# A change to a kernel

A Trainium2 kernel in raw Bass. Each change is traced through the code before it is run; then its result is given, and at the end why.

## The inputs

The reference program's inputs, by name, type and shape:

~~~text
x: float32 [512, 512]
src: int32 [8192]
dst: int32 [8192]
edge_attr_8: float32 [8192, 8]
L0_gnn_Wq: float32 [512, 512]
L0_gnn_bq: float32 [512]
L0_gnn_Wk: float32 [512, 512]
L0_gnn_bk: float32 [512]
L0_gnn_Wv: float32 [512, 512]
L0_gnn_bv: float32 [512]
L0_gnn_Wo: float32 [512, 512]
L0_gnn_bo: float32 [512]
L0_gnn_ln1_g: float32 [512]
L0_gnn_ln1_b: float32 [512]
L0_gnn_ln2_g: float32 [512]
L0_gnn_ln2_b: float32 [512]
L0_gnn_W1: float32 [512, 1024]
L0_gnn_b1: float32 [1024]
L0_gnn_W2: float32 [1024, 512]
L0_gnn_b2: float32 [512]
L1_gnn_W_l: float32 [512, 512]
L1_gnn_b_l: float32 [512]
L1_gnn_W_r: float32 [512, 512]
L1_gnn_gamma: float32 [512]
L1_gnn_beta: float32 [512]
L2_gnn_W1: float32 [512, 1024]
L2_gnn_b1: float32 [1024]
L2_gnn_W2: float32 [1024, 512]
L2_gnn_b2: float32 [512]
L3_gnn_eps: float32 []
L3_gnn_W1: float32 [512, 512]
L3_gnn_b1: float32 [512]
L3_gnn_W2: float32 [512, 512]
L3_gnn_b2: float32 [512]
L3_gnn_gamma: float32 [512]
L3_gnn_beta: float32 [512]
~~~

## The kernel

This version passes the check below. Parts that the changes do not touch are left out, as marked.

~~~python
from collections import namedtuple
from contextlib import ExitStack
import concourse.bass as bass
from concourse import mybir
ALU = mybir.AluOpType
ACT = mybir.ActivationFunctionType
AX = mybir.AxisListType
F32 = mybir.dt.float32
F32R = mybir.dt.float32r
BF16 = mybir.dt.bfloat16
F16 = mybir.dt.float16
I32 = mybir.dt.int32
U16 = mybir.dt.uint16
P = 128
N = 512
D = 512
F = 1024
H = 8
HP = H // 2
DH = D // H
E = 8192
NT = N // P
FT = F // P
ET = E // P
BW = 14
NBK = -(-N // BW)
KW = H + 1
BROWS = BW * KW
# ... lines 29 to 31 left out
assert NT * TAKEN + NT * LEFT == N and LEFT * NT <= BW and NBK == NT * BLOCKS + 1
SLOTS = 100
GROUP = 4
NG = SLOTS // GROUP
RING = 2
ACC = 4
STAGES = 3
# ... lines 39 to 44 stand in the diff
HIGHEST = 3e38
UNITS = NT * H // 2
HELD = 8
W_SHIFT = 60.0
TINY = 1e-37
COLS = {}
for _name, _tiles in (("bq", NT), ("bk", NT), ("ln1_g", NT), ("ln1_b", NT), ("ln2_g", NT), ("ln2_b", NT),
                      ("b1_0", FT), ("b_l", NT), ("gamma1", NT), ("beta1", NT), ("b1_2", FT), ("b1_3", NT)):
    COLS[_name] = (sum(t for _, t in COLS.values()), _tiles)
N_COLS = sum(t for _, t in COLS.values())
ROWS = ("bv", "bo", "b2_0", "b2_2", "b2_3", "gamma3", "beta3")
Place = namedtuple("Place", ("full", "rounded"))
def gnn_kernel(nc, x, src, dst, bias, eps, cols, rows, wq, wk, wv, wo, w1_0, w2_0,
               wl_t, wr_t, w1_2, w2_2, w1_3t, w2_3t, out):
    ctx = ExitStack()
    with ctx:
        def sb(name, shape, dt=F32):
            return ctx.enter_context(nc.sbuf_tensor(name, shape, dt))
        def sb_rounded(name, shape):
            at = nc.sbuf_base
            assert at % 32 == 0
# ... lines 66 to 78 left out
        c1, c1_r = sb_rounded("c1", [P, NT, N])
        wide, wide_r = sb_rounded("wide", [P, FT, N])
        big, big_r = sb_rounded("big", [P, NT * KW, N])
# ... lines 82 to 86 left out
        iota_f = sb("iota_f", [P, N])
        ident_b = sb("ident_b", [P, P], BF16)
        before = sb("before", [P, P])
# ... lines 90 to 98 left out
        pairs_i = sb("pairs_i", [1, 1], I32)
        ends_u = sb("ends_u", [1, NBK + 3], U16)
        rows_u = sb("rows_u", [1, SLOTS], U16)
        rounds_i = sb("rounds_i", [1, 1], I32)
# ... lines 103 to 110 left out
        eps_c = sb("eps_c", [P, 1])
        gin_c = sb("gin_c", [P, 1])
        stats = sb("stats", [P, NT, 6])
        stats2 = sb("stats2", [P, NT, 2, 6])
        rcnt_c = sb("rcnt_c", [P, NT])
        mv = sb("mv", [P, NT, 2])
        std = sb("std", [P, NT])
# ... lines 118 to 123 stand in the diff
        steps = rcnt_sb[:, 0:1 + SLOTS]
        def both(view, full, rounded):
            return Place(view(full), view(rounded))
        late = row_bc[:, 1:, :].rearrange("p a n -> p (a n)")
        at, cuts = 0, {}
        for name, words in (("mask", SLOTS * BW), ("bias", HP * P), ("src", P), ("dst", P), ("low", P),
                            ("hot", SLOTS), ("pick", 2 * SLOTS), ("order", 2 * ET)):
# ... lines 131 to 140 left out
        idx_src = z_flat[0:ET, 0:P].bitcast(I32)
        idx_dst = z_flat[0:ET, P:2 * P].bitcast(I32)
# ... lines 143 to 149 left out
        wp = wslot_r[:, 3, :, :].rearrange("p t n -> p (t n)")[:, 0:SLOTS * 2 * KW].rearrange(
            "p (s a k) -> p s a k", a=2, k=KW)
        st_ring = c1_r[:, :, :].rearrange("p t n -> p (t n)")[:, 0:RING * GROUP * 2 * BROWS].rearrange(
            "p (g a w k) -> p g a w k", g=RING, w=BW, k=KW)
        hot_ring = wide_r[:, 0:RING * GROUP, :].rearrange("p (g s) n -> p g s n", g=RING)
        c2 = wslot[:, 0, :, :]
        by_head = big[:, :, :].rearrange("p (t k) n -> p t k n", k=KW)
        counts = by_head[:, :, H, :]
        warm = ident_b[:, :].unsqueeze(1).broadcast_to([P, N // P, P])
        no_edge = t_sb
        q_hi, q_lo, k_lo = x_sb_r, q_t_r, k_t_r
        k_hi = wslot_r[:, 0, :, :]
# ... lines 162 to 167 stand in the diff
        z_at = both(lambda a: a[:, :, :], z_sb, z_sb_r)
        t_at = both(lambda a: a[:, :, :], t_sb, t_sb_r)
        LAST_BANKS = (3, 0, 1, 2)
        FF1_BANKS = (6, 7, 4, 5, 0, 1, 2, 3)
        spare_at = both(lambda a: a[:, :, :, :].rearrange("p t h d -> p (t h d)")[:, 0:NT * D].rearrange(
            "p (t n) -> p t n", t=NT), v_sb, v_sb_r)
        t_lo = both(lambda a: a[:, 3, :, :], wslot, wslot_r)
        wide_at = both(lambda a: a[:, :, :], wide, wide_r)
        wide_lo = both(lambda a: a[:, 1:3, :, :].rearrange("p s t n -> p (s t) n"), wslot, wslot_r)
        c1_hi, c1_lo = both(lambda a: a[:, :, :], q_t, q_t_r), both(lambda a: a[:, :, :], k_t, k_t_r)
        c2_hi = t_lo
        c2_lo = both(lambda a: a[:, 0, :, :], wslot, wslot_r)
        def unit(n):
            return both(lambda a: a[:, n * FT:(n + 1) * FT, :], big, big_r)
        weights = {"w1_0": (unit(0), unit(1)), "w2_0": (unit(2), unit(3)), "w_lr": (unit(0), unit(1)),
                   "w1_2": (unit(2), unit(3)), "w2_2": (unit(0), unit(1)), "w_3": (unit(2), unit(3))}
        def colp(name, t):
            a, _ = COLS[name]
# ... lines 186 to 188 left out
        acc = ctx.enter_context(nc.psum_tensor("acc", [P, ACC * N], F32))
        bank = [acc[:, i * N:(i + 1) * N] for i in range(ACC)]
        bank += [ctx.enter_context(nc.psum_tensor(f"bank{i}", [P, N], F32)) for i in range(ACC, 8)]
        S = {name: sem(name) for name in (
# ... lines 193 to 197 left out
            "rcnt_ready", "dinv_ready", "c1_parts_ready", "loops_added", "c2_hi_ready", "mean_ready",
# ... lines 199 to 201 left out
            "x_sums", "z_scalar", "w_hi", "pick_zeros", "meets_ready", "ranks_mm", "ranks_ready", "ends_mm", "ends_ready", "rounds_ready", "slots_ready", "slots_mm",
            "picks_ready", "rows_ready", "picks_mm", "weights_mm", "weights_read", "round_steps", "built", "pair_mm", "pair_steps",
            "evacuated", "staged", "b_out0", "b_out1", "b_out2", "c2_in", "qkv_mm",
            "qkv_ready",
            "c1_ready", "no_edge_ready", "bv_in", "b_ready", "qk_steps", "st_mm", "lows_found", "e_ready", "e_turned",
            "p_ready", "pv_mm", "x_again", "att_ready", "wo_mm", "ff1_mm",
# ... lines 208 to 214 stand in the diff
                            ("gin_mid", NT)):
            hi_by, lo_by = "scalar", "vector"
            hi_by, lo_by = "hi_" + hi_by, "lo_" + lo_by
            parts[name] = (hi_by, made[hi_by], lo_by, made[lo_by])
            made[hi_by] += tiles
            made[lo_by] += tiles
        qkv_group = [g for g, steps in enumerate([7, 4, 3] + [2] * 13 + [0, 2, 0, 2, 0, 2, 0] + [2]) for _ in range(steps)]
        Z_BANKS = (3, 0, 4, 5)
        LAST_V = range(3 * NT - 2, 3 * NT)
        assert qkv_group[NT * LAST_V[0] - 1] + RING < NG - 1
# ... lines 225 to 235 left out
        def _(sp):
            for t in range(NT):
                sp.dma_start(x_sb[:, t, :], x[t * P:(t + 1) * P, :]).then_inc(S[f"x_in{t}"], 16)
            sp.dma_start(wslot[:, 0, :, :], k_major(wq)).then_inc(S["wq_in"], 16)
            sp.dma_start(wslot[:, 1, :, :], k_major(wk)).then_inc(S["wk_in"], 16)
            sp.dma_start(wslot[:, 2, :, :], k_major(wv)).then_inc(S["wv_in"], 16)
            sp.dma_start(row_bc[:, 0, :], rows[0:1, :].partition_broadcast(P)).then_inc(S["bv_in"], 16)
            for b in range(NBK):
                sp.wait_ge(S["staged"], b + 1)
                for (t, nodes), first, n in block_parts(b):
                    sp.dma_start(by_head[nodes, t, :, :],
                                 stage[first * KW:(first + n) * KW, b % STAGES, :]
                                 ).then_inc(S[f"b_out{b % STAGES}"], 16)
            for k in range(STAGES):
                sp.wait_ge(S[f"b_out{k}"], blocks_out(k, NBK))
            sp.sem_inc(S["b_ready"], 1)
            sp.wait_ge(S["weights_read"], 2)
            sp.dma_start(wslot[:, 3, :, :], k_major(wo)).then_inc(S["wo_in"], 16)
# ... lines 254 to 259 stand in the diff
                sp.dma_start(x_sb[:, t, :], x[t * P:(t + 1) * P, :]).then_inc(S["x_again"], 16)
            sp.wait_ge(S["c2_in"], 16)
            sp.wait_ge(S["pv_mm"], 2 * NT)
            def load(name, matrix, half=None):
                to = weights[name][0].full
                if half is not None:
                    to = to[:, half * NT:(half + 1) * NT, :]
                elif matrix.shape[1] == F:
                    to = to.rearrange("p (k a) n -> p k (a n)", a=2)
# ... lines 269 to 284 stand in the diff
            sp.wait_ge(S["out_done"], 16 * NT)
        @block.gpsimd
        def _(pool):
            nc.gpsimd.iota(steps[:, :], [[1, 1 + SLOTS]], base=0, channel_multiplier=0,
                           allow_small_or_imprecise_dtypes=True).then_inc(S["tables"], 1)
            nc.gpsimd.memset(ident[:, :], 0.0).then_inc(S["pool_order"], 1)
            nc.gpsimd.memset(ones[:, :], 1.0).then_inc(S["pool_order"], 1)
            pool.wait_ge(S["pool_order"], 2)
            nc.gpsimd.affine_select(out=ident[:, :], in_=ident[:, :], compare_op=ALU.not_equal, fill=1.0,
                                    base=0, pattern=[[-1, P]], channel_multiplier=1).then_inc(S["consts"], 1)
            nc.gpsimd.affine_select(out=before[:, :], in_=ones[:, :], compare_op=ALU.is_gt, fill=0.0,
                                    base=0, pattern=[[1, P]], channel_multiplier=-1).then_inc(S["consts"], 1)
            nc.gpsimd.iota(low_f, [[-BW, NBK + 1]], base=(NBK - 1) * BW, channel_multiplier=0,
# ... lines 298 to 303 stand in the diff
            pool.wait_ge(S["lows_ready"], 1)
            node_of = iota_f[:, :].rearrange("p (t c) -> p t c", t=NT)
            for t in range(NT):
                nc.gpsimd.iota(node_of[:, t, 0:TAKEN].rearrange("p (i j) -> p i j", j=BLOCKS),
                               [[1, BW], [BW, BLOCKS]], base=t * TAKEN, channel_multiplier=0,
                               allow_small_or_imprecise_dtypes=True).then_inc(S["tables"], 1)
            nc.gpsimd.iota(node_of[:, :, TAKEN:], [[LEFT, NT], [1, LEFT]], base=NT * TAKEN, channel_multiplier=0,
                           allow_small_or_imprecise_dtypes=True).then_inc(S["tables"], 1)
        @block.scalar
        def _(act):
# ... lines 314 to 323 left out
            def twice(name, t, whole, hi, source, function, done, between=None, **kw):
                nc.scalar.activation(hi.rounded[:, t, :], source, function, **kw).then_inc(S[parts[name][0]], 1)
                if between:
                    between()
                nc.scalar.activation(whole.full[:, t, :], source, function, **kw).then_inc(S[done], 1)
            def ln_relu_parts(n, name, whole, hi, done, ahead=False):
# ... lines 330 to 336 left out
            def ln_relu(n, to, done):
                for t in range(NT):
                    ln_std(n, t)
                    act.wait_ge(S["ln_coef"], n * NT + t + 1)
                    nc.scalar.activation(to[:, t, :], x_sb[:, t, :], ACT.Relu, bias=shift[:, t:t + 1],
                                         scale=rstd[:, t:t + 1]).then_inc(S[done], 1)
            def weight_hi(name, q):
                part = slice(q * FT // 4, (q + 1) * FT // 4)
                lo, hi = weights[name]
                nc.scalar.copy(hi.rounded[:, part, :], lo.full[:, part, :]).then_inc(S[name + "_hi"], 1)
            def to_t(done, banks, to=t_sb, gain=None, offset=None):
                for t in range(NT):
                    act.wait_ge(S["turned"], done + t + 1)
# ... lines 350 to 365 left out
            nc.scalar.activation(x_means[:, :], x_sums[:, :], ACT.Copy, scale=-1.0 / D).then_inc(S["x_sums"], 1)
            act.wait_ge(S["x_sums"], 3)
            for t in range(2):
                nc.scalar.activation(h_sb[:, t, :], x_sb[:, t, :], ACT.Square, bias=x_means[:, t:t + 1],
                                     accum_out=x_squares[:, t:t + 1]).then_inc(S["x_sums"], 1)
            nc.scalar.activation(mv[:, 0:2, 0], x_means[:, :], ACT.Copy, scale=-1.0).then_inc(S["ln_var"], 1)
            act.wait_ge(S["x_sums"], 5)
            nc.scalar.activation(mv[:, 0:2, 1], x_squares[:, :], ACT.Copy, scale=1.0 / D).then_inc(S["ln_var"], 1)
# ... lines 374 to 386 left out
            for q in range(2):
                from_pe = bank[6 + q][:, 0:4 * SLOTS].rearrange("p (h s) -> p s h", h=4)
                nc.scalar.copy(wp[:, 0:SLOTS, 0, 4 * q:4 * q + 4], from_pe).then_inc(S["w_hi"], 1)
# ... lines 390 to 399 left out
            def clear(b):
                nc.scalar.copy(bank[b][0:BROWS, :], zero_c[0:BROWS, :].broadcast_to([BROWS, N])
# ... lines 402 to 410 left out
            for b in range(NBK):
                if b % 8 == 0:
                    _, pairs_end = nc.values_load_multi_w_load_instructions(
# ... lines 414 to 417 left out
                    act.wait_ge(S[f"b_out{b % STAGES}"], blocks_out(b % STAGES, b))
                nc.scalar.copy(stage[0:BROWS, b % STAGES, :], a).then_inc(S["staged"], 1)
                act.wait_ge(S["staged"], b + 1)
                if b >= NBK - ACC:
                    act.sem_inc(S["evacuated"], 1)
                else:
                    nc.scalar.copy(a, zero_c[0:BROWS, :].broadcast_to([BROWS, N])).then_inc(S["evacuated"], 1)
# ... lines 425 to 431 stand in the diff
            for n in range(UNITS):
                if n == 1:
                    counts_out(2)
                    counts_out(3)
                for a in range(2):
                    i, h = 2 * n + a, 2 * (n % 4) + a
                    e = held_e[:, i % HELD, :]
# ... lines 439 to 441 left out
            def hi_part(name, t, hi, source, function=ACT.Copy, **kw):
                nc.scalar.activation(hi.rounded[:, t, :], source, function, **kw).then_inc(S[parts[name][0]], 1)
            act.wait_ge(S["wo_in"], 16)
            for t in range(NT):
                nc.scalar.copy(c1_hi.rounded[:, t, :], t_lo.full[:, t, :]).then_inc(S["wo_hi"], 1)
# ... lines 447 to 518 left out
            for t in range(NT):
                act.wait_ge(S["gin1_mm"], t + 1)
# ... lines 521 to 524 left out
        def _(dve):
            order = [0]
            def link(ins):
                order[0] += 1
                ins.then_inc(S["vector_order"], 1)
                dve.wait_ge(S["vector_order"], order[0])
# ... lines 531 to 535 left out
            def split_lo(name, t, whole, hi, lo=None, ready=None):
                hi_by, before_hi, lo_by, _ = parts[name]
                dve.wait_ge(S[hi_by], before_hi + t + 1)
                if ready:
                    dve.wait_ge(S[ready[0]], ready[1] + t + 1)
                to = whole if lo is None else lo
                nc.vector.tensor_tensor(to.rounded[:, t, :], whole.full[:, t, :], hi.rounded[:, t, :].bitcast(F32),
                                        ALU.subtract).then_inc(S[lo_by], 1)
            def rest_of(name, t, source, hi, lo, scale=None):
                hi_by, before_hi, lo_by, _ = parts[name]
                dve.wait_ge(S[hi_by], before_hi + t + 1)
                if scale is None:
                    ins = nc.vector.tensor_tensor(lo.rounded[:, t, :], source, hi.rounded[:, t, :].bitcast(F32),
                                                  ALU.subtract)
                else:
                    ins = nc.vector.scalar_tensor_tensor(out=lo.rounded[:, t, :], in0=source, scalar=scale,
# ... lines 552 to 554 left out
            def weight_hi(name, q):
                part = slice(q * FT // 4, (q + 1) * FT // 4)
                lo, hi = weights[name]
                nc.vector.tensor_copy(hi.rounded[:, part, :], lo.full[:, part, :]).then_inc(S[name + "_hi"], 1)
            def weight_lo(name, q, after):
                part = slice(q * FT // 4, (q + 1) * FT // 4)
                lo, hi = weights[name]
# ... lines 562 to 564 left out
            def moments(t, source, done):
                link(nc.vector.bn_stats(stats[:, t, :], source[:, t, :]))
                nc.vector.bn_aggr(mv[:, t, :], stats[:, t, :]).then_inc(S[done], 1)
            def ln_coef(n, t, divided=False):
# ... lines 569 to 573 left out
                nc.vector.scalar_tensor_tensor(out=shift[:, c], in0=mv[:, t, 0:1], scalar=-1.0, in1=rstd[:, c],
                                               op0=ALU.mult, op1=ALU.mult).then_inc(S["ln_coef"], 1)
            def ln_plain(n, t, source):
                dve.wait_ge(S["ln_coef"], n * NT + t + 1)
                nc.vector.tensor_scalar(z_sb[:, t, :], source[:, t, :], rstd[:, t:t + 1], shift[:, t:t + 1],
                                        ALU.mult, ALU.add).then_inc(S["z_ready"], 1)
# ... lines 580 to 592 left out
            nc.vector.scalar_tensor_tensor(out=meets, in0=high_f, scalar=tops[:, 1:2], in1=meets_lo,
                                           op0=ALU.is_ge, op1=ALU.mult).then_inc(S["meets_ready"], 1)
# ... lines 595 to 599 left out
            nc.vector.tensor_scalar(low_b, bank[5][0:NBK, 0:P], -1.0, 1.0, ALU.mult, ALU.add).then_inc(S["lows_ready"], 1)
# ... lines 601 to 603 left out
            def ln_coefs(n):
                dve.wait_ge(S["ln_std"], n * NT + NT)
                link(nc.vector.reciprocal(rstd[:, :], std[:, :]))
                nc.vector.scalar_tensor_tensor(out=shift[:, :], in0=mv[:, :, 0], scalar=-1.0, in1=rstd[:, :],
                                               op0=ALU.mult, op1=ALU.mult).then_inc(S["ln_coef"], NT)
# ... lines 609 to 636 left out
            def slot_picks(r, base, c):
# ... lines 638 to 640 left out
                for a in range(2):
                    half = slice(a * ET, (a + 1) * ET)
                    last = nc.vector.tensor_tensor(pick2[half, a, c], bank[4][half, column(PICK)], slot1[half, c],
                                                   ALU.is_equal)
                last.then_inc(S["picks_ready"], 1)
                nc.vector.tensor_single_scalar(rows_u[:, c], bank[4][0:1, column(NEEDS)], float(NBK + 1),
                                               ALU.add).then_inc(S["rows_ready"], 1)
# ... lines 648 to 677 left out
            def left_sides(u, s0):
                c = slice(s0, s0 + GROUP)
                nc.vector.tensor_tensor(
# ... lines 681 to 683 left out
                    wp[:, c, :, :].bitcast(F32).rearrange("p s a k -> p (s a) k").unsqueeze(2).broadcast_to(
                        [P, 2 * GROUP, BW, KW]), ALU.mult).then_inc(S["built"], 1)
# ... lines 686 to 688 left out
            def qkv_out(n):
                t = n % NT
                dve.wait_ge(S["qkv_mm"], n + 1)
                if n < 2 * NT:
                    b = colp("bq" if n < NT else "bk", t)
                    hi, lo = (q_hi, q_lo) if n < NT else (k_hi, k_lo)
                    nc.vector.tensor_scalar(hi[:, t, :], bank[4 + t][:, :], b, None, ALU.add).then_inc(S["qk_steps"], 1)
                    dve.wait_ge(S["qk_steps"], n + 1)
                    ins = nc.vector.scalar_tensor_tensor(out=lo[:, t, :], in0=bank[4 + t][:, :], scalar=b,
                                                         in1=hi[:, t, :].bitcast(F32), op0=ALU.add,
                                                         op1=ALU.subtract)
                else:
                    ins = nc.vector.tensor_tensor(v_sb[:, t, :, 0:DH],
# ... lines 702 to 764 left out
            def edges_out(m):
                source = bank[4][:, :] if m == 0 else c1[:, m, :]
                dve.wait_ge(*((S["c2_turned"], 1) if m == 0 else (S["c1_ready"], 2 if m == 1 else m + 1)))
                nc.vector.tensor_scalar(no_edge[:, m, :], source, 0.0, NO_EDGE, ALU.is_equal, ALU.mult
                                        ).then_inc(S["no_edge_ready"], 1)
            def lowest(n):
# ... lines 771 to 773 left out
                for a in range(2):
# ... lines 775 to 777 left out
                    nc.vector.tensor_tensor_reduce(
                        out=held_e[:, i % HELD, :], in0=bank[2 * (n % 2) + a][:, :], in1=no_edge[:, m, :],
                        scale=-DH ** -0.5, scalar=HIGHEST, op0=ALU.add, op1=ALU.min,
                        accum_out=low_col[:, m, h:h + 1]).then_inc(S["lows_found"], 1)
# ... lines 782 to 789 left out
            def normalise(j):
# ... lines 791 to 795 left out
                nc.vector.tensor_tensor(z_sb[:, m, half * (D // 2):(half + 1) * (D // 2)].rearrange(
                                            "p (h d) -> p h d", h=NT), o[:, :, 0:DH],
                                        rsum[:, half, :].unsqueeze(2).broadcast_to([P, NT, DH]), ALU.mult
                                        ).then_inc(S["att_ready"], 1)
            def on_diagonal(to, column):
                nc.vector.tensor_tensor(to.rearrange("p (t c) -> p t c", t=NT),
                                        ident[:, :].unsqueeze(1).broadcast_to([P, NT, P]),
                                        column[:, :].unsqueeze(2).broadcast_to([P, NT, P]), ALU.mult
                                        ).then_inc(S["deg_diag"], 1)
            def wo_lo(t):
                dve.wait_ge(S["wo_hi"], t + 1)
                nc.vector.tensor_tensor(t_lo.rounded[:, t, :], t_lo.full[:, t, :],
                                        c1_hi.rounded[:, t, :].bitcast(F32), ALU.subtract).then_inc(S["wo_lo"], 1)
# ... lines 809 to 811 left out
            for n in range(UNITS):
# ... lines 813 to 818 left out
                    normalise(n // 2 - 1)
                if n in (5, 7, 9, 11):
                    t = n // 2 - 2
                    nc.vector.tensor_reduce(deg[:, t:t + 1], counts[:, t, :], AX.X, ALU.add
                                            ).then_inc(S["deg_parts"], 1)
                if n == 13:
                    dve.wait_ge(S["deg_parts"], NT)
# ... lines 826 to 831 stand in the diff
                    mark(nc.vector.tensor_tensor(h_sb[:, n // 2 - 3, :], h_sb[:, n // 2 - 3, :], rowp("bo"), ALU.add))
            settle()
            for t in range(NT - 1):
                wo_lo(t)
            normalise(UNITS // 2 - 1)
            wo_lo(NT - 1)
            for t in range(NT):
                rest_of("att", t, bank[t][:, :], t_at, c1_lo)
            dve.wait_ge(S["deg_std"], 1)
            link(nc.vector.reciprocal(dinv_c[:, :], dinv_c[:, :]))
            on_diagonal(dinv_bc, dinv_c)
            for t in range(NT + 1):
                if t < NT:
                    dve.wait_ge(S["wo_mm"], t + 1)
                    link(nc.vector.tensor_tensor(h_sb[:, t, :], bank[4 + t][:, :], h_sb[:, t, :], ALU.add))
# ... lines 847 to 855 left out
            for t in range(NT):
                split_lo("ff_in", t, t_lo, t_at, ready=("t_ready", NT))
# ... lines 858 to 871 left out
            for t in range(NT):
                link(nc.vector.tensor_copy(c1_hi.rounded[:, t, :], c1[:, t, :]))
                nc.vector.tensor_tensor(c1_lo.rounded[:, t, :], c1[:, t, :], c1_hi.rounded[:, t, :].bitcast(F32),
                                        ALU.subtract).then_inc(S["c1_parts_ready"], 1)
# ... lines 876 to 890 left out
            for t in range(NT):
                dve.wait_ge(S["agg1_mm"], t + 1)
# ... lines 893 to 904 left out
            for t in range(NT):
                d = slice(t * P, (t + 1) * P)
                nc.vector.tensor_tensor(c1_lo.rounded[:, t, d], c1[:, t, d], c1_hi.rounded[:, t, d].bitcast(F32),
                                        ALU.subtract).then_inc(S["loops_added"], 1)
# ... lines 909 to 967 left out
            for t in range(NT):
                dve.wait_ge(S["agg2_mm"], t + 1)
# ... lines 970 to 988 left out
            for t in range(NT):
                nc.vector.tensor_copy(c2_hi.rounded[:, t, :], c2[:, t, :]).then_inc(S["c2_hi_ready"], 1)
# ... lines 991 to 1000 left out
            for t in range(NT + 1):
                if t < NT:
                    dve.wait_ge(S["agg2b_mm"], t + 1)
# ... lines 1004 to 1018 left out
            nc.vector.tensor_copy(b2_rows[0], rowp("b2_3")[0:1, :]).then_inc(S["b2_rows"], 1)
            nc.vector.tensor_copy(one_row, ones[0:1, :]).then_inc(S["b2_rows"], 1)
            dve.wait_ge(S["b2_rows"], 2)
            nc.vector.tensor_tensor(b2_rows[1], rowp("b2_3")[0:1, :], b2_rows[0].bitcast(F32), ALU.subtract
                                    ).then_inc(S["b2_rows"], 1)
            for t in range(NT):
                split_lo("gin_mid", t, wide_lo, wide_at, ready=("gin1_ready", 0))
            for t in range(NT):
                c = slice(t, t + 1)
                dve.wait_ge(S["gin2_mm"], t + 1)
# ... lines 1029 to 1031 left out
                mark(nc.vector.scalar_tensor_tensor(out=z_sb[:, t, :], in0=bank[t][:, :], scalar=mv[:, t, 0:1],
                                                    in1=rowp("gamma3"), op0=ALU.subtract, op1=ALU.mult))
                dve.wait_ge(S["ln_std"], 6 * NT + t + 1)
                link(nc.vector.reciprocal(rstd[:, c], std[:, c]))
                nc.vector.scalar_tensor_tensor(out=z_sb[:, t, :], in0=z_sb[:, t, :], scalar=rstd[:, c],
                                               in1=x_sb[:, t, :], op0=ALU.mult, op1=ALU.add
                                               ).then_inc(S["out_ready"], 1)
        @block.tensor
        def _(pe):
            def tile(ap, t):
                return ap[:, t * P:(t + 1) * P]
            def turn(source, first, done):
                for c in range(NT):
                    for t in range(NT):
                        last = nc.tensor.transpose(tile(bank[first + c], t), tile(source[:, t, :], c), ident[:, :])
                    last.then_inc(S[done], 1)
            def turn_by_row(source, first, ready, base, done, between=None):
                for t in range(NT):
                    if between and t == NT // 2:
                        between()
                    pe.wait_ge(S[ready], base + t + 1)
                    for c in range(NT):
                        last = nc.tensor.transpose(tile(bank[first + c], t), tile(source[:, t, :], c), ident[:, :])
                        if t == NT - 1:
                            last.then_inc(S[done], 1)
            def halves(hi, lo, n=NT):
                return [(hi.rounded[:, k, :], lo.rounded[:, k, :]) for k in range(n)]
# ... lines 1059 to 1069 stand in the diff
                    for n, (a, r) in enumerate(terms):
# ... lines 1071 to 1080 stand in the diff
                        pe.wait_ge(*second)
                    for k, (a, r) in enumerate(terms):
                        if ready and m == 0:
                            pe.wait_ge(*ready[k][0])
                        nc.tensor.matmul(bank[banks[m]][:, :], tile(a[0], m), r[0], start=(k == 0 and not started),
                                         stop=False)
                for k, (a, r) in enumerate(terms if by_tile else ()):
                    pe.wait_ge(*ready[k][0])
                    for m in range(by_tile):
                        if k == 0 and m in free:
                            pe.wait_ge(*free[m])
                        nc.tensor.matmul(bank[banks[m]][:, :], tile(a[0], m), r[0], start=(k == 0), stop=False)
                for m in range(by_tile, group):
                    highs(m)
                for m, b in enumerate(banks):
                    if m >= group:
                        highs(m)
                    if m == 0 and weight_lo:
                        pe.wait_ge(S[weight_lo], 4)
                    for k, (a, r) in enumerate(terms):
# ... lines 1101 to 1108 stand in the diff
                    nc.tensor.matmul(bank[b][:, :].rearrange("p (a n) -> p a n", a=N // P), ident_b[:, :], warm, start=True, stop=True)
            def weight(name, n=FT):
                pe.wait_ge(S[name + "_hi"], 4)
                lo, hi = weights[name]
                if n == NT:
                    lo, hi = (Place(*(v.rearrange("p (k a) n -> p k (a n)", a=2) for v in a)) for a in (lo, hi))
                return halves(hi, lo, n)
            def product(banks, lhs, rhs, done, ready=None, base=0):
                for m, b in enumerate(banks):
                    for k, (a, r) in enumerate(zip(lhs, rhs)):
                        if ready and m == 0:
                            pe.wait_ge(S[ready], base + k + 1)
                        last = nc.tensor.matmul(bank[b][:, :], tile(a, m), r, start=(k == 0),
                                                stop=(k == len(lhs) - 1))
                    last.then_inc(S[done], 1)
            def ks(a, n=NT):
                return [a[:, k, :] for k in range(n)]
            lo, hi = (0, 1, 2, 3), (4, 5, 6, 7)
# ... lines 1127 to 1143 left out
            def bias_spread():
                pe.wait_ge(S["bias_column"], 1)
                for a in range(2):
                    last = nc.tensor.matmul(bank[6][a * ET:(a + 1) * ET, P:P + HP],
                                            top_c[:, a:a + 1].broadcast_to([HP, ET]), ident[0:HP, 0:HP],
                                            start=True, stop=True)
                last.then_inc(S["bias_spread"], 1)
            def pair_table(r, c):
# ... lines 1152 to 1167 left out
                for h in range(HP):
                    if type(r) is int:
                        to = bank[6 + h // 2][:, h % 2 * 2 * SLOTS:(h % 2 + 1) * 2 * SLOTS].rearrange(
                            "p (a s) -> p a s", a=2)[:, :, c]
                    else:
                        to = chunk_w[:, h * 2 * GROUP:(h + 1) * 2 * GROUP].rearrange("p (a s) -> p a s", a=2)
                        nc.tensor.matmul(bank[4][:, P:].rearrange("p (a n) -> p a n", n=P), ident_b[:, :],
                                         warm[:, 1:, :], start=True, stop=True)
                    last = nc.tensor.matmul(to, att_b[:, h, :], pick2[:, :, c], start=True, stop=True)
                last.then_inc(S["weights_mm"], 1)
# ... lines 1178 to 1180 left out
            def qkv_step(n):
                to, left, right, k = qkv[n]
# ... lines 1183 to 1189 left out
            def choices(s0, n=GROUP):
                _, held = nc.values_load_multi_w_load_instructions(
# ... lines 1192 to 1194 left out
            def pairs(g, u, held):
                pe.wait_ge(S["built"], g + 1)
                for k in range(GROUP):
                    pe.wait_ge(S["evacuated"], held[k])
                    to = acc[0:BROWS, bass.ds((held[k] & (ACC - 1)) * N, N)]
                    for a in range(2):
                        last = nc.tensor.matmul(to, st_ring[:, u, 2 * k + a, :, :].rearrange("p w k -> p (w k)"),
                                                hot_ring[:, u, k, :], start=False, stop=False, skip_group_check=True)
                    last.then_inc(S["pair_mm"], 1)
            def zeros(banks):
                for b in banks:
                    last = nc.tensor.matmul(bank[b].rearrange("p (a n) -> p a n", n=P),
# ... lines 1207 to 1218 left out
            for i, t in enumerate((0, 2, 1, 3)):
                pe.wait_ge(*((S["z_ready"], t + 1) if t < 2 else (S["z_scalar"], t - 1)))
                for c in range(NT):
                    last = nc.tensor.transpose(tile(bank[Z_BANKS[c]], t), tile(z_sb[:, t, :], c), ident[:, :])
                    if i == NT - 1:
                        last.then_inc(S["turned"], 1)
# ... lines 1225 to 1244 left out
            def scores(n):
# ... lines 1246 to 1248 left out
                for i, (left, right) in enumerate(((q_hi, k_hi), (q_hi, k_lo), (q_lo, k_hi))):
                    for a in range(2):
                        r = slice(a * DH, (a + 1) * DH)
                        last = nc.tensor.matmul(bank[2 * (n % 2) + a][:, :], left[r, k, m * P:(m + 1) * P],
                                                right[r, k, :], start=(i == 0), stop=(i == 2))
                last.then_inc(S["st_mm"], 1)
            def e_turn(n):
                for a in range(2):
                    i = 2 * n + a
                    pe.wait_ge(S["e_ready"], i + 1)
                    if i == 0:
                        pe.wait_ge(S["c1_ready"], 2)
                    if i >= 2:
                        pe.wait_ge(S["p_ready"], i - 1)
                    for t in range(NT):
                        last = nc.tensor.transpose(tile(bank[4 + a], t), tile(held_e[:, i % HELD, :], t), ident[:, :])
                    last.then_inc(S["e_turned"], 1)
            def weighted(n):
                m, half = n // 4, n % 4 // 2
                pe.wait_ge(S["p_ready"], 2 * n + 2)
                if n == 0:
                    pe.wait_ge(S["c1_ready"], NT)
                if n >= 4 and n % 2 == 0:
                    pe.wait_ge(S["att_ready"], n // 2 - 1)
                for a in range(2):
                    h = 2 * (n % 4) + a
                    o = bank[6 + half][:, (h % 4) * (DH + 1):(h % 4 + 1) * (DH + 1)]
                    for t in range(NT):
                        last = nc.tensor.matmul(o, by_head[:, t, h, m * P:(m + 1) * P], v_sb[:, t, h, :],
                                                start=(t == 0), stop=(t == NT - 1))
                if n % 2 == 1:
                    last.then_inc(S["pv_mm"], 1)
            pe.wait_ge(S["staged"], NBK)
            def counts_turn(c):
                for t in range(NT):
                    last = nc.tensor.transpose(tile(bank[4 + c], t), tile(counts[:, t, :], c), ident[:, :])
                last.then_inc(S["c2_turned"], 1)
# ... lines 1286 to 1303 left out
            for t in range(NT):
                pe.wait_ge(S["att_ready"], 2 * NT - 1 if t == NT - 1 else 2 * t + 2)
                for c in range(NT):
                    if t == NT - 1 and c == NT // 2:
                        pe.wait_ge(S["att_ready"], 2 * NT)
                    last = nc.tensor.transpose(tile(bank[c], t), tile(z_sb[:, t, :], c), ident[:, :])
                    if t == NT - 1:
                        last.then_inc(S["turned"], 1)
# ... lines 1312 to 1314 left out
            product_in_parts(hi, halves(t_at, c1_lo), halves(c1_hi, t_lo), reads("att"), "wo_mm", group=2)
# ... lines 1316 to 1321 left out
            product_in_parts(FF1_BANKS, weight("w1_0", NT), halves(t_at, t_lo), reads("ff_in"), "ff1_mm",
                             group=FT, weight_lo="w1_0_lo", second=(S["t_ready"], 2 * NT), by_tile=NT,
                             free={2: (S["rcnt_ready"], 1), 3: (S["dinv_ready"], 1)})
            pe.wait_ge(S["ff1_ready"], NT)
            product_in_parts(hi, halves(wide_at, wide_lo, FT), weight("w2_0"), reads("ff_mid", FT), "ff2_mm",
                             weight_lo="w2_0_lo")
            pe.wait_ge(S["c1_parts_ready"], NT)
# ... lines 1329 to 1347 stand in the diff
            def lin_part(m, left, right, ready, first, done=None):
                to = bank[4 + m][:, :]
                for k in range(NT):
                    if ready:
                        pe.wait_ge(*ready[k][0])
                    nc.tensor.matmul(to, tile(left[k][0], m), right[k][0], start=(first and k == 0), stop=False)
                for k in range(NT):
                    if ready:
                        pe.wait_ge(*ready[k][1])
                    nc.tensor.matmul(to, tile(left[k][0], m), right[k][1], start=False, stop=False)
                    last = nc.tensor.matmul(to, tile(left[k][1], m), right[k][0], start=False,
                                            stop=(not first and k == NT - 1))
                if done:
                    last.then_inc(S[done], 1)
            def back(t):
                pe.wait_ge(S["bn_ready"], t + 1)
                for c in range(NT):
                    if t == c == NT - 1:
                        pe.wait_ge(S["third_added"], 1)
                    to = tile(bank[t], c) if t < NT - 1 else bank[LAST_BANKS[c]][:, 0:P]
                    last = nc.tensor.transpose(to, tile(bn_t[:, t, :], c), ident[:, :])
                    if t == NT - 1 or c == NT - 1:
                        last.then_inc(S["back_mm"], 1)
            pe.wait_ge(S["w_lr_lo"], 2)
            pe.wait_ge(*reads("h1_t")[NT - 1][1])
            for m in range(NT):
                lin_part(m, w_lr[NT:], h1_t, None, True)
            pe.wait_ge(S["w_lr_lo"], 4)
            for m in range(NT):
                lin_part(m, w_lr[:NT], mean, reads("mean") if m == 0 else None, False, "lin1_mm")
                if m >= 1:
                    back(m - 1)
# ... lines 1380 to 1392 stand in the diff
            product_in_parts(hi, w_3[:NT], halves(spare_at, z_at), reads("gin_in"), "gin1_mm",
                             group=NT, weight_lo="w_3_lo", by_tile=NT)
            pe.wait_ge(S["b2_rows"], 3)
            for b in lo:
                nc.tensor.matmul(bank[b][:, :], one_row, b2_rows[0], start=True, stop=False)
                nc.tensor.matmul(bank[b][:, :], one_row, b2_rows[1], start=False, stop=False)
            product_in_parts(lo, halves(wide_at, wide_lo), w_3[NT:], reads("gin_mid"), "gin2_mm", started=True)
def kernel(**inputs):
# ... lines 1401 to 1407 left out
    node_at = np.concatenate([taken, np.arange(NT * TAKEN, N).reshape(NT, LEFT)], axis=1).reshape(N)
# ... lines 1409 to 1432 left out
~~~

## The check

Each version is built for the chip and then run in the instruction-level simulator with its race detector on. The run must end, and the outputs must be finite and agree with the reference within bounds. A version can fail by a data race, a semaphore race, a deadlock, NaN or inf, wrong values, a read of memory that it has not written, or a refusal by the build. The simulator fills memory that was never written with NaN and refuses most reads of bytes that still belong to an earlier tile.

## Change 1, to the kernel above

~~~diff
--- before.py
+++ after.py
@@ -39,6 +39,9 @@
 FIXED = SLOTS - GROUP
 MAX_TRIPS = -(-(ET * NBK - FIXED) // GROUP)
 FLOOR = -3e38
+KEYS = 1024
+EXACT = 4096
+assert E < 2 * EXACT + 1 and N <= KEYS and E * KEYS + N < 2 ** 24
 ENDS, PICK, NEEDS = 130, 200, 400
 LN_EPS = 1e-5
 NO_EDGE = -1e30
@@ -118,6 +121,12 @@
         rstd = sb("rstd", [P, NT])
         shift = sb("shift", [P, NT])
         bn_mean = sb("bn_mean", [P, NT])
+        out_deg = sb("out_deg", [P, NT])
+        row_key = sb("row_key", [P, NT])
+        top_keys = sb("top_keys", [1, 8])
+        top_i = sb("top_i", [1, 2], I32)
+        top_tiles = sb("top_tiles", [1, 2], I32)
+        same_tile = sb("same_tile", [1, 1], I32)
         rsum = sb("rsum", [P, NT, 4])
         dinv_c = sb("dinv_c", [P, NT])
         rcnt_sb = sb("rcnt_sb", [P, N])
@@ -162,6 +171,9 @@
         held_e = wide
         rcnt_bc, dinv_bc = rcnt_sb[:, :], iota_f[:, :]
         bn_t = wide[:, NT:, :]
+        key_row = iota_f[0:1, :]
+        star_hi = both(lambda a: a[:, NT * KW - 4:NT * KW - 2, :], big, big_r)
+        star_c = both(lambda a: a[:, NT * KW - 2:NT * KW, :], big, big_r)
         b2_rows = [k_t_r[0:1, 0, :], k_t_r[0:1, 1, :]]
         one_row = k_t_r[0:1, 2, 0:P]
         h_at = both(lambda a: a[:, :, :], h_sb, h_sb_r)
@@ -208,7 +220,8 @@
             "ff1_ready", "ff2_mm", "deg_mm", "deg_diag", "deg_parts", "deg_std", "third_added", "loop_steps", "c2_turned", "c2_ready",
             "agg1_mm", "lin1_mm", "bn_var", "bn_std", "bn_coef", "bn_ready", "back_mm", "y_ready",
             "agg2_mm", "agg2_ready", "gcn1_mm", "gcn1_ready", "gcn2_mm", "gcn2_ready", "agg2b_mm", "agg3_mm",
-            "agg3_ready", "gin1_mm", "gin1_ready", "gin2_mm", "b2_rows", "out_ready")}
+            "agg3_ready", "key_base", "out_degs", "keys_ready", "keys_row", "tops_ready", "c_star_in", "h1_star_in", "y_star_in",
+            "loops_star_in", "gcn_star_in", "gin1_mm", "gin1_ready", "gin2_mm", "b2_rows", "out_ready")}
         parts, made = {}, {"hi_scalar": 0, "lo_vector": 0}
         for name, tiles in (("att", NT), ("ff_in", NT), ("ff_mid", FT), ("h1", NT), ("h1_t", NT), ("mean", NT), ("y", NT),
                             ("gcn_in", NT), ("gcn_mid", FT), ("gcn_out", NT), ("h3", NT), ("gin_in", NT),
@@ -254,6 +267,8 @@
             for n in range(1, len(ROWS)):
                 sp.dma_start(row_bc[:, n, :], rows[n:n + 1, :].partition_broadcast(P)
                              ).then_inc(S["rows_in"], 16)
+            sp.wait_ge(S["keys_ready"], 1)
+            sp.dma_start(key_row.rearrange("a (p t) -> a p t", t=NT), row_key[:, :]).then_inc(S["keys_row"], 16)
             sp.wait_ge(S["st_mm"], UNITS)
             sp.dma_start(c2, counts).then_inc(S["c2_in"], 16)
             for t in range(NT):
@@ -269,16 +284,37 @@
                 sp.dma_start(to, k_major(matrix)).then_inc(S[name + "_in"], 16)
             load("w1_0", w1_0)
             load("w2_0", w2_0)
+            sp.wait_ge(S["tops_ready"], 1)
+            tops_at = [sp.value_load(top_tiles[0:1, j:j + 1], min_val=0, max_val=NT - 1) for j in range(2)]
+            def star(to, j, source, done):
+                sp.dma_start(to.rounded[:, j:j + 1, :].bitcast(F32),
+                             source.rounded[:, bass.ds(tops_at[j], 1), :].bitcast(F32)).then_inc(S[done], 16)
+            def all_hi(name):
+                hi_by, before_hi, _, _ = parts[name]
+                sp.wait_ge(S[hi_by], before_hi + NT)
             sp.wait_ge(S["ff1_mm"], FT)
             load("w_lr", wl_t, 0)
             load("w_lr", wr_t, 1)
             sp.wait_ge(S["ff2_mm"], NT)
             load("w1_2", w1_2)
+            sp.wait_ge(S["c1_parts_ready"], NT)
+            star(star_c, 0, c1_lo, "c_star_in")
+            all_hi("h1")
+            star(star_hi, 0, z_at, "h1_star_in")
             sp.wait_ge(S["lin1_mm"], NT)
             load("w2_2", w2_2)
+            sp.wait_ge(S["loops_added"], NT)
+            for j in range(2):
+                star(star_c, j, c1_lo, "loops_star_in")
+            all_hi("y")
+            for j in range(2):
+                star(star_hi, j, spare_at, "y_star_in")
             sp.wait_ge(S["gcn1_mm"], FT)
             load("w_3", w1_3t, 0)
             load("w_3", w2_3t, 1)
+            all_hi("gcn_out")
+            for j in range(2):
+                star(star_hi, j, spare_at, "gcn_star_in")
             for t in range(NT):
                 sp.wait_ge(S["out_ready"], t + 1)
                 sp.dma_start(out[t * P:(t + 1) * P, :], z_sb[:, t, :]).then_inc(S["out_done"], 16)
@@ -298,6 +334,8 @@
                            allow_small_or_imprecise_dtypes=True).then_inc(S["tables"], 2)
             nc.gpsimd.iota(need_c[:, :], [[0, 1]], base=-NBK, channel_multiplier=1,
                            allow_small_or_imprecise_dtypes=True).then_inc(S["tables"], 1)
+            nc.gpsimd.iota(row_key[:, :], [[P, NT]], base=0, channel_multiplier=1,
+                           allow_small_or_imprecise_dtypes=True).then_inc(S["key_base"], 1)
             nc.gpsimd.memset(pick, 0.0).then_inc(S["pick_zeros"], 1)
             nc.gpsimd.memset(wp[:, :, 0, H:].bitcast(F32), 1.0).then_inc(S["tables"], 1)
             nc.gpsimd.memset(wp[:, :, 1, H:].bitcast(F32), 0.0).then_inc(S["tables"], 1)
@@ -425,7 +463,8 @@
             nc.scalar.activation(std[:, 0:1], zero_c[:, :], ACT.Exp).then_inc(S["scalar_order"], 1)
             def counts_out(t):
                 act.wait_ge(S["c2_turned"], t + 1)
-                nc.scalar.copy(c1[:, t, :], bank[4 + t][:, :]).then_inc(S["c1_ready"], 1)
+                nc.scalar.activation(c1[:, t, :], bank[4 + t][:, :], ACT.Copy, accum_out=out_deg[:, t:t + 1]
+                                     ).then_inc(S["c1_ready"], 1)
             counts_out(1)
             act.wait_ge(S["no_edge_ready"], 1)
             counts_out(0)
@@ -826,6 +865,22 @@
                     link(nc.vector.tensor_single_scalar(rcnt_c[:, :], deg[:, :], 1.0, ALU.max))
                     link(nc.vector.reciprocal(rcnt_c[:, :], rcnt_c[:, :]))
                     on_diagonal(rcnt_bc, rcnt_c)
+                if n == 3:
+                    dve.wait_ge(S["c1_ready"], NT)
+                    dve.wait_ge(S["key_base"], 1)
+                    nc.vector.scalar_tensor_tensor(out=row_key[:, :], in0=out_deg[:, :], scalar=float(KEYS),
+                                                   in1=row_key[:, :], op0=ALU.mult, op1=ALU.add
+                                                   ).then_inc(S["keys_ready"], 1)
+                if n == 10:
+                    dve.wait_ge(S["keys_row"], 16)
+                    link(nc.vector.max(top_keys[:, :], key_row))
+                    link(nc.vector.tensor_copy(top_i[:, :], top_keys[:, 0:2]))
+                    link(nc.vector.tensor_scalar(top_tiles[:, :], top_i[:, :], P.bit_length() - 1, NT - 1,
+                                                 ALU.logical_shift_right, ALU.bitwise_and))
+                    link(nc.vector.tensor_tensor(same_tile[:, :], top_tiles[:, 0:1], top_tiles[:, 1:2],
+                                                 ALU.is_equal))
+                    nc.vector.tensor_tensor(top_tiles[:, 1:2], top_tiles[:, 1:2], same_tile[:, :],
+                                            ALU.bitwise_xor).then_inc(S["tops_ready"], 1)
                 if n == 4:
                     dve.wait_ge(S["rows_in"], 16 * (len(ROWS) - 1))
                 if n in (6, 8, 10, 12):
@@ -1059,11 +1114,19 @@
             def reads(name, n=NT):
                 hi_by, before_hi, lo_by, before_lo = parts[name]
                 return [((S[hi_by], before_hi + k + 1), (S[lo_by], before_lo + k + 1)) for k in range(n)]
-            def product_by_row(banks, lhs, rhs, ready, done):
+            def starred(to, m, left, right, n, done):
+                for j in range(n):
+                    if m == 0:
+                        for ready in done:
+                            pe.wait_ge(S[ready], 16 * (j + 1))
+                    last = nc.tensor.matmul(to, tile(left.rounded[:, j, :], m), right.rounded[:, j, :], start=False,
+                                            stop=(j == n - 1))
+                return last
+            def product_by_row(banks, lhs, rhs, ready, done, star=None):
                 terms = list(zip(lhs, rhs))
                 for n, (a, r) in enumerate(terms):
                     pe.wait_ge(*ready[n][0])
-                    for i in range(2):
+                    for i in range(1 if star else 2):
                         for m, b in enumerate(banks):
                             nc.tensor.matmul(bank[b][:, :], tile(a[0], m), r[i], start=(n == 0 and i == 0), stop=False)
                 for m, b in enumerate(banks):
@@ -1071,10 +1134,12 @@
                         if m == 0:
                             pe.wait_ge(*ready[n][1])
                         last = nc.tensor.matmul(bank[b][:, :], tile(a[1], m), r[0], start=False,
-                                                stop=(n == len(terms) - 1))
+                                                stop=(not star and n == len(terms) - 1))
+                    if star:
+                        last = starred(bank[b][:, :], m, star_hi, star_c, 2, star)
                     last.then_inc(S[done], 1)
             def product_in_parts(banks, lhs, rhs, ready, done, group=1, weight_lo=None, second=None, started=False,
-                                 by_tile=0, free={}):
+                                 by_tile=0, free={}, star=None):
                 terms = list(zip(lhs, rhs))
                 def highs(m):
                     if second and m == NT:
@@ -1101,8 +1166,11 @@
                         if ready and m == 0:
                             pe.wait_ge(*ready[k][1])
                         nc.tensor.matmul(bank[b][:, :], tile(a[0], m), r[1], start=False, stop=False)
-                        last = nc.tensor.matmul(bank[b][:, :], tile(a[1], m), r[0], start=False,
-                                                stop=(k == len(terms) - 1))
+                        if not star:
+                            last = nc.tensor.matmul(bank[b][:, :], tile(a[1], m), r[0], start=False,
+                                                    stop=(k == len(terms) - 1))
+                    if star:
+                        last = starred(bank[b][:, :], m, star_c, star_hi, 2, star)
                     last.then_inc(S[done], 1)
             def keep_warm(b, n):
                 for _ in range(n):
@@ -1329,19 +1397,16 @@
             h1, c1s = halves(z_at, spare_at), halves(c1_hi, c1_lo)
             for k in range(NT):
                 pe.wait_ge(*reads("h1")[k][0])
-                for i in range(2):
-                    for m in range(NT):
-                        nc.tensor.matmul(bank[m][:, :], tile(h1[k][0], m), c1s[k][i], start=(k == 0 and i == 0),
-                                         stop=False)
+                for m in range(NT):
+                    nc.tensor.matmul(bank[m][:, :], tile(h1[k][0], m), c1s[k][0], start=(k == 0), stop=False)
             pe.wait_ge(S["h_ready"], 2 * NT)
             turn(h_sb, 4, "turned")
             for k in range(NT):
                 pe.wait_ge(*reads("h1")[k][1])
                 for m in range(NT):
-                    last = nc.tensor.matmul(bank[m][:, :], tile(h1[k][1], m), c1s[k][0], start=False,
-                                            stop=(k == NT - 1))
-                    if k == NT - 1:
-                        last.then_inc(S["agg1_mm"], 1)
+                    nc.tensor.matmul(bank[m][:, :], tile(h1[k][1], m), c1s[k][0], start=False, stop=False)
+            for m in range(NT):
+                starred(bank[m][:, :], m, star_hi, star_c, 1, ("c_star_in", "h1_star_in")).then_inc(S["agg1_mm"], 1)
             lo_w, hi_w = weights["w_lr"]
             w_lr = halves(hi_w, lo_w, FT)
             h1_t, mean = halves(t_at, t_lo), halves(wide_at, wide_lo)
@@ -1380,13 +1445,15 @@
             back(NT - 1)
             keep_warm(4, 12)
             pe.wait_ge(S["loops_added"], NT)
-            product_by_row(hi, halves(spare_at, z_at), halves(c1_hi, c1_lo), reads("y"), "agg2_mm")
+            product_by_row(hi, halves(spare_at, z_at), halves(c1_hi, c1_lo), reads("y"), "agg2_mm",
+                           star=("loops_star_in", "y_star_in"))
             product_in_parts(lo + hi, weight("w1_2", NT), halves(t_at, t_lo), reads("gcn_in"), "gcn1_mm",
                              group=NT, weight_lo="w1_2_lo", by_tile=NT)
             pe.wait_ge(S["gcn1_ready"], NT)
             product_in_parts(lo, halves(wide_at, wide_lo, FT), weight("w2_2"), reads("gcn_mid", FT), "gcn2_mm",
                              weight_lo="w2_2_lo")
-            product_in_parts(hi, halves(c1_hi, c1_lo), halves(spare_at, z_at), reads("gcn_out"), "agg2b_mm")
+            product_in_parts(hi, halves(c1_hi, c1_lo), halves(spare_at, z_at), reads("gcn_out"), "agg2b_mm",
+                             star=("gcn_star_in",))
             pe.wait_ge(S["c2_ready"], NT)
             product_by_row(lo, halves(t_at, h_at), halves(c2_hi, c2_lo), reads("h3"), "agg3_mm")
             w_3 = weight("w_3")
~~~

### Trace

1. Hunks in order.
- Constants KEYS, EXACT and an assert.
- Six small SBUF tensors: out_deg, row_key, top_keys, top_i, top_tiles, same_tile.
- Views: key_row over iota_f row 0; star_hi and star_c over big tiles 32..33 and 34..35.
- Nine semaphores, from key_base to gcn_star_in.
- SP: key DMA, two value_loads, star DMAs from c1_lo, z_at and spare_at.
- Pool: iota into row_key.
- ScalarE: counts_out gains accum_out.
- VectorE: keys at n == 3, top tiles at n == 10.
- TensorE: `starred`, a `star` argument in both products, agg1 rewritten, agg2 and agg2b passed a star.

2. Is the idea arithmetically sound? Taking the constant EXACT as the largest count below which every integer is exact in the rounded format, c1_lo is nonzero only for entries above 4096. With E = 8192, two such raw entries would need 8194 edges, so agg1 needs one row. After self loops, two entries of 4097 are possible (4096 + 4096 = 8192 edges), so two rows are needed. Rows are source nodes on c1's partitions, and out_deg sums c1[:, t, :] along the free axis, so the key follows the right row. The counts match n = 1 for agg1 and n = 2 for the others.

3. Keys: deg * 1024 + 128 * t + p. The largest is 8192 * 1024 + 511 = 8389119, below 2^24, so fp32 holds it exactly. `P.bit_length() - 1` is 8 - 1 = 7; shifting by 7 and masking with 3 gives t. If both tops share tile 2, the equality gives 1 and 2 ^ 1 = 3; distinct tiles stay unchanged. Results lie in 0..3, within `max_val=NT - 1`, and the two tiles always differ, so nothing is added twice. Every VectorE step in the chain is wrapped in `link`, and the last signals tops_ready.

4. Who writes row_key first? Pool's iota, with key_base; VectorE waits `S["key_base"], 1`. out_deg has all four columns once c1_ready reaches NT: scalar makes (1), (0), then (2), (3) at its n == 1. VectorE at n == 3 waits for 4. Scalar's n == 1 comes after unit 0 only, and weighted(0) on TensorE also needs that count. The placement of counts_turn(2) and (3) is in lines left out; nothing printed makes them depend on VectorE beyond n == 3.

5. key_row overwrites iota_f. The DMA waits keys_ready, which follows c1_ready, which follows TensorE's `pe.wait_ge(S["staged"], NBK)`; hot building is over by then. The next writer, `on_diagonal(dinv_bc, dinv_c)`, is on VectorE after the linked max. The destination shape [1, 128, 4] against [128, 4] has equal elements; the b_out copy also pairs differing shapes. 512 elements cover `key_row` fully, so max reads no stale table values.

6. Could SP deadlock? It waits keys_ready (VectorE n == 3) after the rows_in DMAs that VectorE needs at n == 4 were issued. VectorE at n == 10 waits keys_row, issued before SP's st_mm wait. Then tops_ready is waited for after st_mm reaches 16. Later, `load("w1_2")` precedes all_hi("h1"), w2_2 precedes all_hi("y"), and w_3 precedes all_hi("gcn_out"), so no awaited stage needs a load behind its own wait in the printed order.

7. Space in big: units 0..3 take tiles 0..31; stars take 32..35. Those are heads 5, 6, 7 of t = 3 and counts tile 3. SP has waited c2_in 16 and pv_mm 8, so by_head and the c2 copy are finished. The degree reduce of counts tile 3 is at VectorE n = 11, before c1_parts_ready. The old bytes are free when the star DMAs write.

8. Operands. h1 is `halves(z_at, spare_at)`, so hi is z_at, and star copies z_at. y and gcn_out use spare_at as hi, and star copies spare_at. agg2 drops a[0] times r[1] and adds star_hi times star_c; agg2b drops a[1] times r[0] and adds star_c times star_hi. Stop flags end at j == n - 1. agg3 passes no star: two passes and the old stop.

9. Reuse of stars: the loops copy into star_c 0 comes after lin1_mm reaches NT, later than agg1 on TensorE, whose matmuls complete in program order. The gcn star copy follows gcn1_mm, after agg2. Sources: later overwriting of c1_lo follows agg1_mm, which comes only after c_star_in and h1_star_in were waited for. c1_hi, still read by agg1, needs the wait before those rewrites as well.

10. The waits in `starred`: with done = ("loops_star_in", "y_star_in"), n = 2, m = 0, j = 0 gives `pe.wait_ge(S[ready], 16 * (j + 1))`, that is 16; then a matmul reads slot 0; j = 1 waits for 32. For agg1, each of c_star_in and h1_star_in has one DMA of 16, so 16 means landed.

11. Does 16 mean slot 0 landed for the pairs? SP runs `for j in range(2): star(star_c, j, c1_lo, "loops_star_in")` with no wait between. Both DMAs are in flight and both add 16 to one semaphore. Per the Trainium skill's DMA page, each DMA's increments come from up to 16 engines finishing independently, completion is not FIFO per issuing engine, and two in-flight DMAs sharing a semaphore let a wait for 16 pass on a mixture, for instance 10 of the first and 6 of the second. Nothing in the code forbids that mixture.

12. Does another wait close it? TensorE before agg2 waits `S["loops_added"], NT` and the hi and lo counts of y. These order sources, not star landings. y_star_in has the same form: both copies follow all_hi("y") back to back. gcn_star_in repeats it, its two copies following all_hi("gcn_out"). By contrast the kernel gives x_in{t} and b_out0..2 their own semaphores, and where rows_in is shared, the printed wait is for the full 16 * 6.

13. Could a full wait at j = 1 save it? The 32 wait comes after the j = 0 matmul has already read star_hi[:, 0] and star_c[:, 0]. That matmul is ordered only by the ambiguous 16. The data would usually be right in a run, but the wait can be met by different increments, and that does not depend on values.

14. Remaining legality: max over [1, 512] into [1, 8], bit operations on int32, and fp32-viewed DMA copies without a cast look legal. The Trainium skill does not say how the builder encodes the integer immediates 7 and 3; no printed line objects.

15. Weighing: arithmetic, lifetimes and SP order close. The fault standing is the intermediate wait for 16 on loops_star_in, y_star_in and gcn_star_in, each shared by two unordered DMAs; loops_star_in is met first, at agg2. The race it leaves on slot 0 is a consequence of that. The forecast is that the race detector reports a semaphore race.

Verdict before the run: it fails with a semaphore race (chance of passing: 12 in 100).

### Result

The version failed with a semaphore race.

~~~text
SemaphoreRace: PE (I-4744) waits for semaphore $244 loops_star_in >= 16, which can be met by SP (I-211) (incremented it to 16) and also by SP (I-218) (incremented it to 32): on hardware the wait may pass after either.
~~~

## Trying a fix

Steps 11 and 13 already found this: SP's two star copies (I-211, I-218) take loops_star_in to 16 and 32, and PE I-4744 waits for 16. `starred` must wait for 16 * n before its first matmul, which mends y_star_in and gcn_star_in too.

~~~diff
--- before.py
+++ after.py
@@ -1117,7 +1117,7 @@
             def starred(to, m, left, right, n, done):
                 for j in range(n):
-                    if m == 0:
+                    if m == 0 and j == 0:
                         for ready in done:
-                            pe.wait_ge(S[ready], 16 * (j + 1))
+                            pe.wait_ge(S[ready], 16 * n)
                     last = nc.tensor.matmul(to, tile(left.rounded[:, j, :], m), right.rounded[:, j, :], start=False,
                                             stop=(j == n - 1))
~~~

At 32 both copies of a pair have landed and no increment remains uncounted; agg1 still waits for 16 from its single copies. SP issues both copies of a pair without needing the product that waits, so no deadlock is added. Slots are rewritten only after lin1_mm or gcn1_mm. The remaining risk is a fault behind this one: a left-out line that reuses a copied source, or the rounded arithmetic of the dropped pass. Both look less likely than a pass. Chance of passing: 85 in 100.

The patched version passed the check.

The run confirms that the full wait removes the reported race and that no second fault shows; the patched version was not run on a chip. The patch cures the fault. It gives up a possible overlap: the slot 0 matmul can no longer start before the second copy of its pair lands. All three pairs pass through the one patched wait, so the run tests them together. The printed code shows no other place to mend.

## Why change 1 failed

The deciding rule is on the Trainium skill's DMA page: a DMA's increments come from engines that finish independently, so where DMAs in flight on one semaphore are not ordered with each other, only their full total on it shows that the data landed. Before the change these products read `c1_lo` in place, behind compute counts such as `loops_added`, and no star DMA existed. A chip could read slot 0 while part of it is stale; that outcome is not run here.

The trace in hindsight. Steps 10 to 13 decided it, down to the semaphore met first. Two steps are false in a detail. Step 1 counts "Nine semaphores, from key_base to gcn_star_in", but the diff adds ten, `out_degs` among them; nothing in the verdict rests on the count. Step 3 says "Every VectorE step in the chain is wrapped in `link`", but four of the five are. The last, with `ALU.bitwise_xor`, increments `tops_ready`, which SP waits for, so nothing is lost.

The patched version keeps the key arithmetic, the star slots, SP's order and the operands, so its pass settles the doubts of steps 6 and 14 for the simulator and the build only. Step 4 left the place of `counts_turn` open. Step 2 assumed what `EXACT` means in the rounded format.

To carry over. When several DMAs that may be in flight together add to one semaphore, check that each wait on it counts all of them, or give each its own semaphore; a wait for 16 per slot does not identify the first DMA. For such DMAs, an increment that the wait does not count is safe only when it is ordered after the wait or after the increments that the wait counts.
